# A change to a kernel

A Trainium2 kernel in raw Bass for eight cores. Each change is traced through the code before it is run; then its result is given, and at the end why.

## The inputs

From the reference program:

~~~python
kernel_name = 'mk_seq_preln_d1_jaxref_2048_523892'
def setup_inputs(seed: int = 0):
    np.random.seed(seed)
    _w = jnp.asarray
    def _L0_attn_setup():
        import jax, jax.numpy as jnp
        import numpy as np
        DIM = 2048
        N_HEAD = 16
        HEAD_DIM = DIM // N_HEAD
        key = jax.random.key(seed)
        k1, k2, k3 = jax.random.split(key, 3)
        B, N = (8, 4096)
        x = jax.random.normal(k1, (B, N, DIM), dtype=jnp.float32)
        w_qkv = jax.random.normal(k2, (3 * DIM, DIM), dtype=jnp.float32) * DIM ** (-0.5)
        w_proj = jax.random.normal(k3, (DIM, DIM), dtype=jnp.float32) * DIM ** (-0.5)
        return {'x': x, 'w_qkv': w_qkv, 'w_proj': w_proj}
    _L0_attn_in = _L0_attn_setup()
    def _L0_ffn_setup():
        import jax, jax.numpy as jnp
        import numpy as np
        LHS_BITS = 8
        RHS_BITS = 8
        def fake_quant(x, bits, axes):
            qmax = 2.0 ** (bits - 1) - 1.0
            amax = jnp.max(jnp.abs(x), axis=axes, keepdims=True)
            scale = jnp.where(amax > 0, amax / qmax, jnp.ones_like(amax))
            q = jnp.clip(jnp.round(x / scale), -qmax, qmax) * scale
            return x + jax.lax.stop_gradient(q - x)
        key = jax.random.key(seed)
        k1, k2, k3 = jax.random.split(key, 3)
        B, S, D, F = (4, 2048, 2048, 2048)
        x = jax.random.normal(k1, (B, S, D), dtype=jnp.float32)
        kernel = jax.random.normal(k2, (D, F), dtype=jnp.float32) * (1.0 / np.sqrt(D))
        bias = jax.random.normal(k3, (F,), dtype=jnp.float32) * 0.02
        return {'x': x, 'kernel': kernel, 'bias': bias}
    _L0_ffn_in = _L0_ffn_setup()
    _d = {
        "L0_attn_x": _L0_attn_in["x"],
        "L0_attn_w_qkv": _L0_attn_in["w_qkv"],
        "L0_attn_w_proj": _L0_attn_in["w_proj"],
        "L0_ffn_kernel": _L0_ffn_in["kernel"],
        "L0_ffn_bias": _L0_ffn_in["bias"],
    }
    _x0 = _d["L0_attn_x"]
    _d["L0_attn_x"] = jax.random.normal(jax.random.fold_in(jax.random.key(seed), 1), (1, 8192, 2048), dtype=_x0.dtype)
    del _x0
    return _d
~~~

## The kernel

This version passes the check below. Parts that the changes do not touch are left out, as marked.

~~~python
import numpy as np
import ml_dtypes
import concourse.bass as bass
import concourse.mybir as mybir
from concourse.bass_utils import run_bass_kernel_spmd
BF = ml_dtypes.bfloat16
F32 = mybir.dt.float32
BF16 = mybir.dt.bfloat16
F16 = mybir.dt.float16
I16 = mybir.dt.int16
I8 = mybir.dt.int8
AF = mybir.ActivationFunctionType
# ... lines 13 to 15 left out
NT, NC, NE, NG = 8, 16, 48, 32
# ... lines 17 to 21 left out
NW, NX = 6, 4
HEADE, SE0, NP = 4, 6, 18
TAILE = NE - SE0 - 2 * NP
VT = 6
JOBS = ([(e, 0) for e in range(HEADE)] + [(e, 1) for e in range(HEADE)]
# ... lines 27 to 29 left out
NJ = len(JOBS)
JIDX = {jb: j for j, jb in enumerate(JOBS)}
NH = 2 * SE0
NQ = NJ - TAILE
# ... lines 34 to 36 left out
YORD = ([(k, u) for u in range(4) for k in range(2)]
        + [(k, u) for k in range(2, NT) for u in range(4)])
YIDX = {ku: y for y, ku in enumerate(YORD)}
L0, LP = P0 + 5, 6
# ... lines 41 to 43 left out
def _qbank(j):
    if j >= NQ:
        return SLOTB[(j - NQ) % 3]
# ... lines 47 to 49 left out
QBANK = [_qbank(j) for j in range(NJ)]
QPREV = [max([i for i in range(j) if QBANK[i] == QBANK[j]], default=None)
         for j in range(NJ)]
# ... lines 53 to 60 left out
def prod(p, m):
    if p == 0 and m in (2, 5):
        return 1 if m == 2 else 2
    if m in (2, 5):
        return 7 * p - 5 + (4 if m == 2 else 5)
    o = {1: 1, 4: 2, 3: 3, 7: 6, 6: 7}[m]
    if p == NP - 1 and m in (7, 6):
        o -= 2
    return 2 + 7 * p + o
def panel_steps(p):
    return (0, 1) if p < 2 else (1 + (p % 3 == 0) + (p % 6 == 1), 1)
def build_program():
    nc = bass.Bass("TRN2", target_bir_lowering=False,
                   dynamic_dma_scratch_size=8192)
    d_xatt = nc.dram_tensor("x_att", [NL, D], F32, kind="ExternalInput").ap()
    d_xres = nc.dram_tensor("x_res", [NL, D], F32, kind="ExternalInput").ap()
    d_wqkv = nc.dram_tensor("wqkv", [128 * NE, D], F32, kind="ExternalInput").ap()
    d_wp = nc.dram_tensor("wp", [512, 8192], F32, kind="ExternalInput").ap()
# ... lines 79 to 84 stand in the diff
    d_ks = nc.dram_tensor("ks_spill", [1, D], F32).ap()
    d_bq = nc.dram_tensor("bq_spill", [1, D], F32).ap()
    BASE = 8448
    def A(name, shape, dt, offset):
        return nc.alloc_sbuf_tensor_at(name, shape, dt, offset=BASE + offset)
    aT = A("aT", [128, 16384], F16, offset=0)
    qT = A("qT", [128, 16384], BF16, offset=32768)
    kT = A("kT", [128, 16384], BF16, offset=65536)
    vT = A("vT", [128, 16384], BF16, offset=98304)
    wpq = [A(f"wpq{u}", [128, 8192], BF16,
             offset=131072 + 16384 * u if u < 3 else 188416) for u in range(4)]
    wqb = [A(f"wqb{i}", [128, 2048], BF16,
             offset=180224 + 4096 * i if i < NW else 98304 + 4096 * (i - NW))
           for i in range(NW + NX)]
    sA = {m: A(f"sA{m}", [128, 4096], F16, offset=o)
          for m, o in ((1, 131072), (6, 139264), (7, 147456))}
    wS = {m: A(f"wS{m}", [128, 1024], BF16, offset=o)
          for m, o in ((2, 155648), (5, 157696), (6, 159744), (7, 161792),
                       (1, 208896))}
    part = [A(f"part{i}", [128, 512], F32, offset=216800 + 2048 * i)
            for i in range(2)]
    Ebuf = [A(f"Ebuf{i}", [128, 512], BF16, offset=204800 + 1024 * i)
            for i in range(2)]
# ... lines 108 to 113 stand in the diff
              offset=(131072 + 8192 * t) if t < 6 else (65536 + 8192 * (t - 6)))
            for t in range(NT)]
    abuf = [A(f"abuf{i}", [128, 2048], F16, offset=81920 + 4096 * i)
            for i in range(4)]
    wkf = [A(f"wkf{i}", [128, 2048], F32, offset=163840 + 8192 * i)
           for i in range(2)]
    kqr = [A(f"kqr{i}", [128, 2048], I8, offset=212704 + 2048 * i)
           for i in range(2)]
    bia = A("bia", [128, 2048], F32, offset=65536)
    kM = A("kM", [128, 128], F32, offset=204800)
    kMT = A("kMT", [128, 128], F32, offset=205312)
    kE = A("kE", [128, 256], F32, offset=205824)
    kRow = A("kRow", [128, 256], F32, offset=206848)
    kSm = A("kSm", [128, 32], F32, offset=207872)
    hst = A("hst", [128, 256], F32, offset=204800)
    sT = qT
    xqT = A("xqT", [128, 16384], BF16, offset=32768)
    yI = A("yI", [128, 16384], I16, offset=32768)
    xr = A("xr", [128, 16384], F32, offset=65536)
    kq = [A(f"kq{u}", [128, 8192], BF16,
            offset=16384 if u == 0 else 131072 + 16384 * (u - 1))
          for u in range(4)]
    V8 = [A(f"V8{i}", [128, 2048], BF16, offset=4096 * i) for i in range(2)]
    zb = A("zb", [128, 2048], F32, offset=8192)
    qx = A("qx", [128, 2048], BF16, offset=180224)
    bqb = A("bqb", [128, 2048], F32, offset=0)
    ksb = A("ksb", [128, 2048], F32, offset=212704)
    tt = [A(f"tt{i}", [128, 2048], F32, offset=184320 + 8192 * i)
# ... lines 142 to 153 left out
    C_MV2 = [196 + 2 * t for t in range(8)]
    C_NMU = [212 + t for t in range(8)]
    C_RS2 = [220 + t for t in range(8)]
    C_AM = [228 + t for t in range(8)]
    C_SC = [287 + t for t in range(8)]
    C_RR = [244 + t for t in range(8)]
    C_SX = [252 + t for t in range(8)]
    C_YM = [260, 262]
    C_SY = [268 + t for t in range(8)]
    C_RY = [276 + t for t in range(8)]
    C_EPS = 284
# ... lines 165 to 170 stand in the diff
            sems[name] = nc.semaphore(name).__enter__()
            cnt[name] = 0
        return sems[name]
    def inc(instr, name, k=1):
        h = S_(name)
        instr.then_inc(h, k)
        cnt[name] += k
        return (name, cnt[name])
    def wt(eng, handle):
        eng.wait_ge(S_(handle[0]), handle[1])
    def xr_half(b, h):
        c0 = 8192 * h + 1024 * b
        return xr[:, c0:c0 + 1024]
    def xr_quarter(b, u):
        c0 = 8192 * (u // 2) + 1024 * b + 512 * (u % 2)
# ... lines 186 to 195 left out
    def qkv_dst(e, h):
        T = (qT, kT, vT)[e // 16]
# ... lines 198 to 208 left out
    def piece_cols(t):
        c0 = 96 + 32 * (t - VT)
# ... lines 211 to 220 left out
    def w_half(p, i, h):
        return wqb[wslot(pair_cols(p)[i])][:, 1024 * h:1024 * (h + 1)]
# ... lines 223 to 225 left out
    def wait_job_evac(eng, j):
        if j % 2 == 0:
            eng.wait_ge(S_("qEvV"), j // 2 + 1)
        else:
            eng.wait_ge(S_("qEvS"), j // 2 + 1)
    with nc.Block() as blk:
        @blk.sync
        def _(sync):
            for t in range(NT):
                inc(sync.dma_start(xbuf[t][:, :],
                                   d_xatt[128 * t:128 * (t + 1), :]),
                    f"xL{t}", 16)
                if t == 0:
# ... lines 239 to 244 stand in the diff
                "bL", 16)
            for ft in range(NC):
                if ft == 1:
                    sync.wait_ge(S_("bQ"), 1)
                    inc(sync.dma_start(d_bq[:, :], bia[0:1, :]), "bSt", 16)
                sync.wait_ge(S_("kQ"), ft + 1)
                if ft + 2 < NC:
                    inc(sync.dma_start(
                        wkf[ft % 2][:, :],
                        d_wk[128 * (ft + 2):128 * (ft + 3), :]),
                        f"kL{ft % 2}", 16)
                u, f4 = ft // 4, ft % 4
                inc(sync.dma_start(
                    d_kq[128 * u:128 * (u + 1), 2048 * f4:2048 * (f4 + 1)],
# ... lines 259 to 285 stand in the diff
                    sync.wait_ge(S_("yRg"), 1)
# ... lines 287 to 300 stand in the diff
                "bqL", 16)
# ... lines 302 to 317 stand in the diff
                sync.wait_ge(S_("yRq"), i + 1)
                inc(sync.dma_start(
                    d_out[128 * k:128 * (k + 1), c0:c1],
                    xr_cols(k, c0, c1)), "oS", 16)
            sync.wait_ge(S_("oS"), 16 * (NT + 4))
        @blk.gpsimd
        def _(g):
            def wq_load(e):
                inc(g.dma_start(wqb[wslot(e)][:, :],
                                d_wqkv[128 * e:128 * (e + 1), :]),
                    f"wL{wslot(e)}", 16)
# ... lines 329 to 345 left out
                h = inc(g.tensor_tensor(rs, m2[:, :, 1],
                                        cc(C_NHALF).broadcast_to([128, 4]),
                                        ALU.pow), "aRs4")
                wt(g, h)
                inc(g.tensor_tensor(nb, m2[:, :, 0], rs, ALU.mult), "aRs4")
            def w_sums(p):
                wait_pair_loaded(g, p)
                if p >= 1:
                    g.wait_ge(S_("sMM"), prod(p - 1, 5))
                inc(g.tensor_tensor(wS[2][:, :], w_half(p, 1, 0), w_half(p, 1, 1),
# ... lines 356 to 361 stand in the diff
                    g.wait_ge(S_("kSp1"), 128)
                    g.wait_ge(S_("qMM"), NJ)
                else:
                    g.wait_ge(S_("pMM"), 28 + u)
                inc(g.dma_start(kq[u][:, :], d_kq[128 * u:128 * (u + 1), :],
                                max_dma_last_dim=2048), f"kqL{u}", 16)
            g.wait_ge(S_("vNh"), 1)
            rstd(0)
            for e in range(NW):
                if e < 5:
# ... lines 372 to 379 left out
                wq_load(e)
            for e in range(2):
                g.wait_ge(S_("qMM"), JIDX[(e, 1)] + 1)
                wq_load(e + NW + NX)
            w_sums(0)
            for e in range(2, NW):
                g.wait_ge(S_("qMM"), JIDX[(e, 1)] + 1)
                wq_load(e + NW + NX)
            for p in range(1, NP + 1):
                if p < NP:
# ... lines 390 to 397 stand in the diff
            g.wait_ge(S_("sMM"), prod(NP - 1, 1))
            wp_load(0, 0)
            wp_load(0, 1)
            g.wait_ge(S_("sMM"), prod(NP - 1, 6))
            wp_load(0, 2)
            wp_load(0, 3)
            for i in range(4):
                wp_load(1, i)
            g.wait_ge(S_("kQ"), NC - 1)
            wp_load(2, 0)
# ... lines 408 to 416 left out
            for n in range(NG):
# ... lines 418 to 426 left out
            for y in range(4 * (NT - 1)):
# ... lines 428 to 430 left out
                inc(g.tensor_tensor(tt[k % 3][:, cs], tt[k % 3][:, cs], bqb[:, cs],
                                    ALU.add), "yB")
            k = NT - 2
# ... lines 434 to 438 left out
            inc(g.tensor_tensor(h1, h1, tt[k % 3][:, 1024:2048], ALU.add), "yRg")
        @blk.scalar
        def _(s):
# ... lines 442 to 445 left out
            def norm4(t):
                s.wait_ge(S_("aRs4"), 2 * (t - VT) + 2)
# ... lines 448 to 453 left out
            def at_evac(t):
                s.wait_ge(S_("aT"), 2 * t + 2)
                src = pH[1][:, :].rearrange("p (c n) -> p c n", c=8)
                inc(s.copy(at_dst(t, 1), src), "aEvS")
            def q_evac(j):
                e, h = JOBS[j]
                s.wait_ge(S_("qMM"), j + 1)
                if e < 16:
                    inc(s.activation(qkv_dst(e, h), qkv_src(j), AF.Copy,
                                     scale=SCALE), "qEvS" if j % 2 else "qEvV")
                else:
                    inc(s.copy(qkv_dst(e, h), qkv_src(j)), "qEvS")
            def c_early(p):
# ... lines 467 to 470 left out
                s.wait_ge(S_("sMM"), prod(p, 4))
                inc(s.activation(qkv_dst(e2, 0), bank_src(st + 1), AF.Copy,
                                 scale=pair_scale(p)), "sC21")
                s.wait_ge(S_("sMM"), prod(p, 3))
                inc(s.activation(qkv_dst(e1, 1), bank_src(st + 2), AF.Copy,
                                 scale=pair_scale(p)), "sC12")
            def m2_copy(p):
                s.wait_ge(S_("sMM"), prod(p, 2))
                if p >= 2:
                    s.wait_ge(S_("sC22"), p - 1)
# ... lines 481 to 491 left out
                inc(i, "sEx")
            def mask(g):
                if g == 0:
                    s.wait_ge(S_("cN"), 16)
                    s.wait_ge(S_("sT"), NP)
                if g == 1:
                    s.wait_ge(S_("sC11"), NP)
                if g >= 2:
                    s.wait_ge(S_("sEx"), g - 1)
                inc(s.copy(pF[3 + g % 2].rearrange("p (j n) -> p j n", j=4),
# ... lines 502 to 514 stand in the diff
                    s.wait_ge(S_("lMu"), b + 1)
                    if b >= 1:
                        s.wait_ge(S_("lQ"), 2 * b)
                inc(s.activation(zb[:, cs], xr_half(b, h), AF.Identity,
                                 bias=cc(C_NMU[b])), "lC")
            def l_rstd(b):
                h = inc(s.activation(cc(C_RS2[b]), cc(C_MV2[b] + 1), AF.Ln,
                                     bias=cc(C_EPS)), "sS")
                wt(s, h)
                inc(s.activation(cc(C_RS2[b]), cc(C_RS2[b]), AF.Exp,
                                 scale=-0.5), "lRs")
# ... lines 526 to 554 left out
            for p in range(NP):
                c_early(p)
                if p + 1 < NP:
                    m2_copy(p + 1)
            for j in range(NH + 1, NQ, 2):
                q_evac(j)
                if j >= NQ - 3:
                    mask((j - NQ + 3) // 2)
            for sl in range(NS + 2):
                if 1 <= sl <= TAILE and (NQ + sl - 1) % 2 == 1:
                    q_evac(NQ + sl - 1)
                b, r = (sl - L0) // LP, (sl - L0) % LP
                if 0 <= b < NT:
                    if r < 2:
                        l_center(b, r)
                    if 3 <= r < 5:
                        l_round(b, r - 3)
                if sl < NG:
                    exps(sl)
                if 2 <= sl < NG + 2:
                    st_evac(sl - 2)
                if sl < NG and sl % 4 == 3:
                    xres_load(sl // 4)
                if sl + 2 < NG:
# ... lines 579 to 584 stand in the diff
                if r >= 8 and r % 4 == 0 and r // 4 < NT - 1:
                    y_round(r // 4)
            k = NT - 1
            s.wait_ge(S_("yS"), NT)
            for c0, c1 in LASTC[1:]:
                cs = slice(c0, c1)
                inc(s.activation(y_int(k)[:, cs], tt[k % 3][:, cs], AF.Relu,
                                 scale=cc(C_RY[k])), "yQ")
        @blk.vector
        def _(v):
            def stats(t):
# ... lines 596 to 604 left out
                inc(v.tensor_scalar(cc(C_MV[t] + 1), cc(C_MV[t] + 1), EPS, None,
                                    ALU.add), "aVar")
# ... lines 607 to 614 left out
            def stats4(t):
# ... lines 616 to 636 left out
                h1 = inc(v.tensor_scalar(m2[0:32, :, 1], m2[0:32, :, 1], EPS, None,
                                         ALU.add), "vS")
# ... lines 639 to 644 left out
            def x_transp(t):
                for i in range(4):
                    v.wait_ge(S_("aN4"), 4 * (t - VT) + i + 1)
                    inc(v.transpose(piece_dst(t, i),
                                    abuf[t % 4][:, 512 * i:512 * (i + 1)]), "aTd")
            def at_evac(t, both=False):
                v.wait_ge(S_("aT"), 2 * t + 1)
                src = pH[0][:, :].rearrange("p (c n) -> p c n", c=8)
                inc(v.tensor_copy(at_dst(t, 0), src), "aEvV")
                if both:
                    v.wait_ge(S_("aT"), 2 * t + 2)
                    src = pH[1][:, :].rearrange("p (c n) -> p c n", c=8)
                    inc(v.tensor_copy(at_dst(t, 1), src), "aEvS")
            def q_evac(j):
                e, h = JOBS[j]
                v.wait_ge(S_("qMM"), j + 1)
                if e < 16:
                    inc(v.tensor_scalar(qkv_dst(e, h), qkv_src(j), SCALE, None,
                                        ALU.mult), "qEvV")
                else:
                    inc(v.tensor_copy(qkv_dst(e, h), qkv_src(j)), "qEvV")
# ... lines 666 to 670 left out
            def bias_quant():
# ... lines 672 to 677 left out
                h = inc(v.tensor_scalar(bia[:, :], bia[:, :],
                                        cc(C_KR), MAGIC, ALU.mult, ALU.add),
# ... lines 680 to 737 left out
            def x_sum(m):
# ... lines 739 to 743 left out
                out, i0, i1, op = {
                    1: (sA[1][:, :], a11, a22, ALU.add),
                    6: (sA[6][:, :], a11, a12, ALU.add),
                    7: (sA[7][:, :], a21, a22, ALU.add),
                    4: (a21, a21, a11, ALU.subtract),
                    3: (a12, a12, a22, ALU.subtract)}[m]
                inc(v.tensor_tensor(out, i0, i1, op), "vSx")
            def x_back(h):
                a11, a21, a12, a22 = (aT[:, 4096 * i:4096 * (i + 1)]
                                      for i in range(4))
                v.wait_ge(S_("sMM"), prod(NP - 1, 3 if h else 4))
                if h:
                    inc(v.tensor_tensor(a12, a12, a22, ALU.add), "vXb")
                else:
                    inc(v.tensor_tensor(a21, a21, a11, ALU.add), "vXb")
            def w_diffs(p):
# ... lines 760 to 767 stand in the diff
                                    ALU.subtract), "wSd")
            def m5_add(p):
                v.wait_ge(S_("sMM"), prod(p, 5))
                v.wait_ge(S_("sE2"), p + 1)
                inc(v.scalar_tensor_tensor(
                    part[p % 2][:, :], pF[3 * (p % 2) + 2][:, :], pair_scale(p),
                    part[p % 2][:, :], ALU.mult, ALU.add), "sWp")
            def m1_sub(p):
                v.wait_ge(S_("sMM"), prod(p, 1))
                v.wait_ge(S_("sWp"), p + 1)
                inc(v.scalar_tensor_tensor(
                    part[p % 2][:, :], pF[3 * (p % 2)][:, :], pair_scale(p),
                    part[p % 2][:, :], ALU.mult, ALU.subtract), "sT")
            def c_late(p, i):
                e1, e2 = pair_cols(p)
                if i == 0:
                    if e1 == 16:
                        v.wait_ge(S_("bSt"), 16)
                    v.wait_ge(S_("sMM"), prod(p, 7))
                    v.wait_ge(S_("sT"), p + 1)
                    inc(v.scalar_tensor_tensor(
                        qkv_dst(e1, 0), bank_src(3 * (p % 2) + 1), pair_scale(p),
                        part_src(p), ALU.mult, ALU.add), "sC11")
                else:
                    v.wait_ge(S_("sMM"), prod(p, 6))
                    inc(v.scalar_tensor_tensor(
                        qkv_dst(e2, 1), bank_src(3 * (p % 2) + 2), pair_scale(p),
                        part_src(p), ALU.mult, ALU.add), "sC22")
# ... lines 796 to 800 left out
                    ALU.max, negate=True), "vMx")
            def a_recip(g):
                v.wait_ge(S_("sEx"), g + 1)
                if g >= 2:
                    v.wait_ge(S_("gNm"), g - 1)
                inc(v.reciprocal(cc(C_RD[g % 2], 4), cc(C_DEN[g % 2], 4)),
                    "vRc")
            def a_transp(g):
                v.wait_ge(S_("gNm"), g + 1)
                if g == 0:
                    v.wait_ge(S_("kRs"), 16 * NC)
# ... lines 812 to 817 stand in the diff
                    v.wait_ge(S_(f"xrL{b}"), 16)
                xq4 = xr_quarter(b, u)
                h = inc(v.tensor_tensor(xq4, pF[SLOTB[(P0 + 4 * b + u) % 3]][:, :], xq4,
                                        ALU.add), "pEv")
                wt(v, h)
                return inc(v.bn_stats(cc(C_BN2[b % 2] + 6 * u, 6), xq4), "vS")
            def l_mean(b, h):
                wt(v, h)
                h = inc(v.bn_aggr(cc(C_MV2[b], 2), cc(C_BN2[b % 2], 24)), "vS")
                wt(v, h)
                inc(v.tensor_scalar(cc(C_NMU[b]), cc(C_MV2[b]), -1.0, None,
# ... lines 829 to 834 left out
            def l_scale(b, h0, h1):
                wt(v, h0)
                wt(v, h1)
                h = inc(v.tensor_tensor(cc(C_AM[b]), cc(C_AM[b]),
                                        cc(C_AM[b] + 8), ALU.max), "vS")
                wt(v, h)
                scale_of(cc(C_AM[b]), cc(C_SC[b]), cc(C_RR[b]), "lR")
                v.wait_ge(S_("lRs"), b + 1)
                inc(v.tensor_tensor(cc(C_SX[b]), cc(C_SC[b]), cc(C_RS2[b]),
                                    ALU.mult), "lSx")
# ... lines 845 to 852 stand in the diff
                y = YIDX[(k, u)]
                v.wait_ge(S_("yMM"), y + 1)
                if u == 0:
                    v.wait_ge(S_("lSx"), k + 1)
                if k == 0 and u == 0:
                    v.wait_ge(S_("ksL"), 16)
                cs = slice(512 * u, 512 * (u + 1))
                return inc(v.scalar_tensor_tensor(
                    tt[k % 3][:, cs], pF[y % 4][:, :], cc(C_SX[k]),
                    ksb[:, cs], ALU.mult, ALU.mult), "yEv")
            def y_bias(h, cs):
                wt(v, h)
                t7 = tt[(NT - 1) % 3][:, cs]
                return inc(v.tensor_tensor(t7, t7, bqb[:, cs], ALU.add), "vS")
# ... lines 867 to 872 left out
            def y_add_half(k):
                v.wait_ge(S_("yZ"), k + 1)
                h0 = xr_half(k, 0)
                inc(v.scalar_tensor_tensor(h0, y_int(k)[:, 0:1024], cc(C_SY[k]), h0,
                                           ALU.mult, ALU.add), "yR")
            def y_add(k):
                v.wait_ge(S_("yZ"), k + 1)
                inc(v.scalar_tensor_tensor(xr_tile(k), halves(y_int(k)),
                                           cc(C_SY[k]), xr_tile(k), ALU.mult,
                                           ALU.add), "yR")
# ... lines 883 to 904 left out
            v.wait_ge(S_("qEvV"), 2)
# ... lines 906 to 914 left out
            for p in range(NP):
# ... lines 916 to 921 left out
                if p + 1 < NP:
# ... lines 923 to 933 left out
            for j in range(NH, NQ):
# ... lines 935 to 939 left out
            for sl in range(NS + 1):
                if sl < NG:
                    row_max(sl)
                if 1 <= sl <= NG:
                    a_transp(sl - 1)
                f = sl - 1
                if 0 <= f < TAILE and (NQ + f) % 2 == 0:
                    q_evac(NQ + f)
                if P0 <= f < Y0:
                    b, u = (f - P0) // 4, (f - P0) % 4
# ... lines 950 to 955 stand in the diff
                    if f > Y0 and YORD[f - Y0 - 1][1] == 3:
                        y_scale(YORD[f - Y0 - 1][0])
                    if k == NT - 1:
                        h_ev = y_bias(h_ev, slice(512 * u, 512 * (u + 1)))
                    if k == NT - 1 and u >= 1:
                        if u == 1:
                            wt(v, h_ev)
                            h_y0 = inc(v.reduce_max(
                                cc(C_YM[k % 2] + 1), tt[k % 3][:, 0:1024], AX.X),
                                "vS")
# ... lines 966 to 970 left out
                if sl < NG:
                    a_recip(sl)
                b, r = (sl - L0) // LP, (sl - L0) % LP
                if 0 <= b < NT:
                    if r == 1:
                        h_l0 = l_max(b, 0)
                    elif r == 2:
                        l_scale(b, h_l0, l_max(b, 1))
                    elif r >= 4:
                        l_quant(b, r - 4)
                r = sl - Y0 - 7
                if r in (3, 4):
                    y_add(r - 3)
                if r >= 8 and r % 4 == 0 and r // 4 < NT - 2:
                    y_add(r // 4)
                if sl == NS - 2:
                    y_add_half(NT - 2)
            k = NT - 1
            for h2, (f0, f1) in enumerate(LASTF):
# ... lines 990 to 996 left out
                v.wait_ge(S_("yMM"), 4 * NT + h2)
# ... lines 998 to 1011 left out
            for i, (c0, c1) in enumerate(LASTC):
# ... lines 1013 to 1020 left out
                inc(v.scalar_tensor_tensor(xp, y_int(k)[:, c0:c1], cc(C_SY[k]), xp,
                                           ALU.mult, ALU.add), "yRq")
        @blk.tensor
        def _(tn):
            def a_transpose(t):
                tn.wait_ge(S_("aN"), t + 1)
                for hb in range(2):
                    if t >= 1:
                        tn.wait_ge(S_("aEvV" if hb == 0 else "aEvS"), t)
                    for j in range(8):
                        c = 8 * hb + j
                        tr = tn.transpose(pH[hb][:, 128 * j:128 * (j + 1)],
                                          abuf[t % 4][:, 128 * c:128 * (c + 1)],
                                          ident[:, :])
                    inc(tr, "aT")
            def q_part(j, c0, c1):
                e, h = JOBS[j]
                if c0 == 0:
# ... lines 1039 to 1042 left out
                    if j == NH:
                        tn.wait_ge(S_("sT"), NP - 1)
                    elif j == NH + 1:
                        tn.wait_ge(S_("sC11"), NP - 1)
                    elif j == NH + 2:
                        tn.wait_ge(S_("sC22"), NP - 1)
                    elif j == NQ + 2:
                        tn.wait_ge(S_("sC22"), NP)
                for c in range(c0, c1):
                    if c == NC // 2 and j in (NH, NQ):
# ... lines 1053 to 1060 left out
            def q_tiles(j, t0, t1, a=0, b=NC):
# ... lines 1062 to 1065 left out
                if 4 * h + t1 <= VT:
                    tn.wait_ge(S_("aEvV"), 4 * h + t1)
                    tn.wait_ge(S_("aEvS"), 4 * h + t1)
                else:
                    tn.wait_ge(S_("aTd"), 4 * (4 * h + t1 - VT))
# ... lines 1071 to 1076 left out
                if t1 == 4 and b == NC:
                    inc(mm, "qMM")
            def product(p, m):
                st = 3 * (p % 2)
                a11, x4, x3, a22 = (aT[:, 4096 * i:4096 * (i + 1)]
                                    for i in range(4))
                w, x, bank = {
                    2: (wS[2][:, :], a11, st + 1), 5: (wS[5][:, :], a22, st + 2),
                    1: (wS[1][:, :], sA[1][:, :], st),
                    4: (w_half(p, 1, 1), x4, st + 1),
                    3: (w_half(p, 0, 0), x3, st + 2),
# ... lines 1088 to 1106 stand in the diff
                        wait_job_evac(tn, (5, 11)[p])
                        tn.wait_ge(S_("vSx"), 1)
                elif m == 4:
                    wait_pair_loaded(tn, p)
                    tn.wait_ge(S_("sE2"), p + 1)
                    if p == 0:
                        tn.wait_ge(S_("vSx"), 4)
                elif m == 3:
                    tn.wait_ge(S_("sWp"), p + 1)
# ... lines 1116 to 1122 stand in the diff
                first = m in (2, 5, 1)
                for c in range(NC // 2):
                    mm = tn.matmul(pF[bank][:, :], w[:, 128 * c:128 * (c + 1)],
                                   x[:, 512 * c:512 * (c + 1)],
                                   start=first and c == 0, stop=c == NC // 2 - 1,
                                   skip_group_check=not first)
                inc(mm, "sMM")
            def scores(g):
                if g == 0:
                    tn.wait_ge(S_("qEvV"), NQ // 2)
                    tn.wait_ge(S_("qEvS"), NQ // 2)
                    tn.wait_ge(S_("sC11"), NP)
                    tn.wait_ge(S_("sC21"), NP)
                if g == 16:
                    tn.wait_ge(S_("qEvV"), NJ // 2)
                    tn.wait_ge(S_("qEvS"), NJ // 2)
                    tn.wait_ge(S_("sC12"), NP)
                    tn.wait_ge(S_("sC22"), NP)
                tn.wait_ge(S_("sMk"), g + 1)
                for j in range(4):
                    out = pF[3 + g % 2][:, 128 * j:128 * (j + 1)]
                    c0 = 512 * g + 128 * j
# ... lines 1145 to 1154 stand in the diff
                    cs = slice(128 * j, 128 * (j + 1))
                    c0 = 512 * (g % 4) + 128 * j
                    mm = tn.matmul(pF[2][:, cs],
                                   V8[(g // 4) % 2][:, c0:c0 + 128],
                                   aTT[g % 2][:, cs], start=True, stop=True)
                inc(mm, "tO")
            def p_part(b, u, c0, c1):
                f = P0 + 4 * b + u
                if c0 == 0:
                    if u == 0:
                        tn.wait_ge(S_("sSt"), 4 * b + 3)
                    if b == 0:
                        tn.wait_ge(S_(f"wpL{u}"), 64)
                    if f - 3 < P0:
                        wait_job_evac(tn, NQ + f - 3)
                    else:
                        tn.wait_ge(S_("pEv"), f - 3 - P0 + 1)
                for m in range(c0, c1):
                    if u == 0 and m == 12:
                        tn.wait_ge(S_("sSt"), 4 * b + 4)
                    mm = tn.matmul(pF[SLOTB[f % 3]][:, :],
                                   sT[:, 2048 * b + 128 * m:
                                      2048 * b + 128 * (m + 1)],
                                   wpq[u][:, 512 * m:512 * (m + 1)],
                                   start=(m == 0), stop=(m == NC - 1))
                if c1 == NC:
                    inc(mm, "pMM")
            def y_part(k, u, c0, c1):
# ... lines 1183 to 1189 stand in the diff
                        tn.wait_ge(S_("pEv"), 32)
                    if y == 0:
                        tn.wait_ge(S_("pEv"), 31)
                        tn.wait_ge(S_("sSt"), NG)
                        tn.wait_ge(S_("sEx"), NG)
                    if y >= 4:
                        tn.wait_ge(S_("yEv"), y - 3)
                w = kq[u].rearrange("p (f c n) -> p c f n", f=4, c=NC, n=128)
                for c in range(c0, c1):
                    mm = tn.matmul(pF[y % 4][:, :],
                                   xqT[:, 2048 * k + 128 * c:
# ... lines 1201 to 1205 left out
            def y_last():
                k, u = NT - 1, 3
                w = kq[u].rearrange("p (f c n) -> p c f n", f=4, c=NC, n=128)
                for h, (f0, f1) in enumerate(LASTF):
                    if h == 0:
                        tn.wait_ge(S_("yEv"), 4 * NT - 4)
                    elif h == 1:
                        tn.wait_ge(S_("sEx"), NG)
                    else:
                        tn.wait_ge(S_("pEv"), 32)
                    for c in range(NC):
                        mm = tn.matmul(pF[3 + h][:, 0:128 * (f1 - f0)],
                                       xqT[:, 2048 * k + 128 * c:
# ... lines 1219 to 1261 left out
            for p in range(NP):
# ... lines 1263 to 1265 left out
                if p + 1 < NP:
                    product(p + 1, 2)
                    product(p + 1, 5)
                product(p, 7)
                product(p, 6)
            for j in range(NH, NQ):
                q_part(j, 0, NC)
            for sl in range(NS):
                if 1 <= sl < NG:
                    scores(sl)
                for half in range(2):
# ... lines 1277 to 1282 stand in the diff
                        p_part((sl - P0) // 4, (sl - P0) % 4, c0, c1)
                    elif sl < NS - 1:
                        y_part(*YORD[sl - Y0], c0, c1)
                    elif half == 0:
                        y_last()
                    if half == 1 and 2 <= sl <= NG + 1:
                        av(sl - 2)
    return nc
_CACHE = {}
def _host_inputs(L0_attn_x, L0_attn_w_qkv, L0_attn_w_proj, L0_ffn_kernel,
                 L0_ffn_bias):
    x = np.ascontiguousarray(np.asarray(L0_attn_x, dtype=np.float32)[0])
    Wqkv = np.asarray(L0_attn_w_qkv, dtype=np.float32)
    Wqkv = np.ascontiguousarray(
        Wqkv.reshape(NE, 128, 4, NC, 32).transpose(0, 2, 4, 3, 1)).reshape(128 * NE, D)
    Wp = np.asarray(L0_attn_w_proj, dtype=np.float32).reshape(4, 512, NC, 128)
    Wp = np.ascontiguousarray(Wp.transpose(0, 3, 2, 1)).reshape(512, 8192)
    Wk = np.asarray(L0_ffn_kernel, dtype=np.float32).reshape(NC, 128, NC, 128)
    Wk = np.ascontiguousarray(Wk.transpose(2, 1, 3, 0)).reshape(D, D)
# ... lines 1302 to 1307 stand in the diff
    neg = m.astype(BF)
    a2 = np.arange(2)
    a4 = np.arange(4)
    a8 = np.arange(8)
    a16 = np.arange(16)
    toks = (128 * a8[:, None, None] + a16[None, :, None]
            + 16 * a8[None, None, :]).reshape(-1)
    in_maps, rows_all = [], []
    for k in range(8):
        rows = (a16[None, None, :, None] * 512 + 64 * k
                + 8 * a8[:, None, None, None] + 2 * a4[None, :, None, None]
                + a2[None, None, None, :]).reshape(-1)
        rows_all.append(rows)
        xa = x[1024 * k + toks]
        xa = np.concatenate([
            xa[:128 * VT].reshape(128 * VT, 4, NC, 32).transpose(0, 2, 1, 3).reshape(
                128 * VT, D),
            xa[128 * VT:].reshape(NT - VT, 4, 32, 4, 512).transpose(
                0, 3, 2, 1, 4).reshape(128 * (NT - VT), D)])
        in_maps.append({
# ... lines 1328 to 1334 stand in the diff
    in_maps, rows_all = _host_inputs(L0_attn_x, L0_attn_w_qkv, L0_attn_w_proj,
                                     L0_ffn_kernel, L0_ffn_bias)
    if "p" not in _CACHE:
        _CACHE["p"] = build_program()
    res = run_bass_kernel_spmd(_CACHE["p"], in_maps, core_ids=list(range(8)))
    out = np.empty((1, 8192, 2048), dtype=np.float32)
    for k in range(8):
        out[0, rows_all[k]] = res.results[k]["out"]
    return out
~~~

## The check

Each version is built for the chip and then run in the instruction-level simulator with its race detector on. The run must end, and the outputs must be finite and agree with the reference within bounds. A version can fail by a data race, a semaphore race, a deadlock, NaN or inf, wrong values, a read of memory that it has not written, or a refusal by the build. The simulator fills memory that was never written with NaN and refuses most reads of bytes that still belong to an earlier tile.

## Change 1, to the kernel above

~~~diff
--- before.py
+++ after.py
@@ -79,6 +79,7 @@
     d_wk = nc.dram_tensor("wk", [D, D], F32, kind="ExternalInput").ap()
     d_bias = nc.dram_tensor("bias", [1, D], F32, kind="ExternalInput").ap()
     d_ident = nc.dram_tensor("ident", [128, 128], F16, kind="ExternalInput").ap()
+    d_idb = nc.dram_tensor("idb", [128, 128], BF16, kind="ExternalInput").ap()
     d_neg = nc.dram_tensor("neg", [128, 128], BF16, kind="ExternalInput").ap()
     d_out = nc.dram_tensor("out", [NL, D], F32, kind="ExternalOutput").ap()
     d_kq = nc.dram_tensor("kq_spill", [512, 8192], I8).ap()
@@ -108,6 +109,7 @@
     aTT = [A(f"aTT{i}", [128, 512], BF16, offset=206848 + 1024 * i)
            for i in range(2)]
     ident = A("ident", [128, 128], F16, offset=210944)
+    idb = A("idb", [128, 128], BF16, offset=210944)
     neg = A("neg", [128, 128], BF16, offset=211200)
     cols = A("cols", [128, 312], F32, offset=211456)
     xbuf = [A(f"xbuf{t}", [128, 2048], F32,
@@ -165,6 +167,8 @@
     C_NHALF = 285
     pF = [nc.alloc_psum_tensor(f"pF{i}", [128, 512], F32) for i in range(6)]
     pH = [nc.alloc_psum_tensor(f"pH{i}", [128, 1024], F16) for i in range(2)]
+    pV = pH[0][:, :].bitcast(BF16)
+    pL = pH[1][:, :].bitcast(BF16)
     sems, cnt = {}, {}
     def S_(name):
         if name not in sems:
@@ -239,6 +243,7 @@
                     inc(sync.dma_start(ident[:, :], d_ident[:, :]), "cL", 16)
             inc(sync.dma_start(neg[:, :], d_neg[:, :]), "cN", 16)
             sync.wait_ge(S_("qMM"), 8)
+            inc(sync.dma_start(idb[:, :], d_idb[:, :]), "cI", 16)
             inc(sync.dma_start(wkf[0][:, :], d_wk[0:128, :]), "kL0", 16)
             inc(sync.dma_start(wkf[1][:, :], d_wk[128:256, :]), "kL1", 16)
             inc(sync.dma_start(bia[:, :], d_bias.partition_broadcast(128)),
@@ -259,27 +264,6 @@
                     kqr[ft % 2][:, :]), f"kSp{ft % 2}", 16)
                 inc(sync.dma_start(d_ks[:, 128 * ft:128 * (ft + 1)],
                                    kRow[0:1, 0:128]), "kRs", 16)
-            def v_transpose(b):
-                if b == 0:
-                    sync.wait_ge(S_("qEvV"), NQ // 2)
-                    sync.wait_ge(S_("qEvS"), NQ // 2)
-                    sync.wait_ge(S_("sC11"), NP)
-                    sync.wait_ge(S_("sC21"), NP)
-                elif b == 4:
-                    sync.wait_ge(S_("qEvV"), NJ // 2)
-                    sync.wait_ge(S_("qEvS"), NJ // 2)
-                    sync.wait_ge(S_("sC12"), NP)
-                    sync.wait_ge(S_("sC22"), NP)
-                if b >= 2:
-                    sync.wait_ge(S_("tO"), 4 * b - 4)
-                inc(sync.dma_start_transpose(
-                    V8[b % 2].rearrange("p (c n) -> p c n", c=NC),
-                    vT[:, 2048 * b:2048 * (b + 1)]), f"vT{b}", 16)
-            def l_transpose(b):
-                sync.wait_ge(S_("lQ"), 2 * b + 2)
-                inc(sync.dma_start_transpose(
-                    xqT[:, 2048 * b:2048 * (b + 1)].rearrange(
-                        "p (c n) -> p c n", c=NC), qx[:, :]), f"lT{b}", 16)
             def out_store(k):
                 sync.wait_ge(S_("yR"), k + 1)
                 if k == NT - 2:
@@ -287,14 +271,6 @@
                 inc(sync.dma_start(
                     d_out[128 * k:128 * (k + 1), :].rearrange(
                         "p (h c) -> p h c", h=2), xr_tile(k)), "oS", 16)
-            for b in range(5):
-                v_transpose(b)
-            l_transpose(0)
-            v_transpose(5)
-            v_transpose(6)
-            l_transpose(1)
-            v_transpose(7)
-            l_transpose(2)
             sync.wait_ge(S_("tO"), NG)
             sync.wait_ge(S_("bSt"), 16)
             inc(sync.dma_start(bqb[:, :], d_bq.partition_broadcast(128)),
@@ -302,16 +278,7 @@
             sync.wait_ge(S_("kRs"), 16 * NC)
             inc(sync.dma_start(ksb[:, :], d_ks.partition_broadcast(128)),
                 "ksL", 16)
-            l_transpose(3)
-            l_transpose(4)
-            out_store(0)
-            l_transpose(5)
-            out_store(1)
-            l_transpose(6)
-            out_store(2)
-            out_store(3)
-            l_transpose(7)
-            for k in range(4, NT - 1):
+            for k in range(NT - 1):
                 out_store(k)
             k = NT - 1
             for i, (c0, c1) in enumerate(LASTC):
@@ -356,6 +323,10 @@
                                     ALU.add), "wSg")
                 inc(g.tensor_tensor(wS[5][:, :], w_half(p, 0, 0), w_half(p, 0, 1),
                                     ALU.add), "wSg")
+                if p >= 1:
+                    g.wait_ge(S_("sMM"), prod(p - 1, 1))
+                inc(g.tensor_tensor(wS[1][:, :], w_half(p, 0, 0), w_half(p, 1, 1),
+                                    ALU.add), "wSg")
             def kq_load(u):
                 if u == 0:
                     g.wait_ge(S_("kSp0"), 128)
@@ -390,8 +361,8 @@
                     w_sums(p)
                 e = NW + NX + NW + 2 * (p - 3)
                 if p >= 3 and e < NE:
-                    g.wait_ge(S_("wSg"), 2 * p)
-                    g.wait_ge(S_("wSd"), 3 * p)
+                    g.wait_ge(S_("wSg"), 3 * p)
+                    g.wait_ge(S_("wSd"), 2 * p)
                     g.wait_ge(S_("sMM"), prod(p - 1, 3))
                     wq_load(e)
                     wq_load(e + 1)
@@ -502,13 +473,16 @@
                            neg[:, :].unsqueeze(1).broadcast_to([128, 4, 128])), "sMk")
             def xres_load(b):
                 s.wait_ge(S_("tS"), 4 * b + 4)
-                s.wait_ge(S_(f"vT{b}"), 16)
+                s.wait_ge(S_("vP"), 2 * b + 2)
                 inc(s.dma_start(
                     xr_tile(b), d_xres[128 * b:128 * (b + 1), :].rearrange(
                         "p (h c) -> p h c", h=2)), f"xrL{b}", 16)
             def st_evac(g):
                 s.wait_ge(S_("tO"), g + 1)
                 inc(s.copy(sT[:, 512 * g:512 * (g + 1)], pF[2][:, :]), "sSt")
+            def lt_evac(n):
+                s.wait_ge(S_("lT"), n + 1)
+                inc(s.copy(xqT[:, 1024 * n:1024 * (n + 1)], pL), "lE")
             def l_center(b, h):
                 cs = slice(1024 * h, 1024 * (h + 1))
                 if h == 0:
@@ -579,6 +553,9 @@
                     mask(sl + 2)
                 if 0 <= b < NT and r == 0:
                     l_rstd(b)
+                b2, r2 = (sl - L0 - 6) // LP, (sl - L0 - 6) % LP
+                if 0 <= b2 < NT and r2 < 2:
+                    lt_evac(2 * b2 + r2)
                 r = sl - Y0 - 5
                 if r in (3, 4):
                     y_round(r - 3)
@@ -760,8 +737,6 @@
                 wait_pair_loaded(v, p)
                 if p >= 1:
                     v.wait_ge(S_("sMM"), prod(p - 1, 6))
-                inc(v.tensor_tensor(wS[1][:, :], w_half(p, 0, 0), w_half(p, 1, 1),
-                                    ALU.add), "wSd")
                 inc(v.tensor_tensor(wS[6][:, :], w_half(p, 1, 0), w_half(p, 0, 0),
                                     ALU.subtract), "wSd")
                 inc(v.tensor_tensor(wS[7][:, :], w_half(p, 0, 1), w_half(p, 1, 1),
@@ -812,6 +787,13 @@
                 if g >= 2:
                     v.wait_ge(S_("tO"), g - 1)
                 inc(v.transpose(aTT[g % 2][:, :], Ebuf[g % 2][:, :]), "vTr")
+            def v8_evac(m):
+                v.wait_ge(S_("vP"), m + 1)
+                if m >= 4:
+                    v.wait_ge(S_("tO"), 2 * m - 6)
+                inc(v.tensor_copy(
+                    V8[(m // 2) % 2][:, 1024 * (m % 2):1024 * (m % 2) + 1024],
+                    pV), "vE")
             def p_evac(b, u):
                 v.wait_ge(S_("pMM"), 4 * b + u + 1)
                 if u == 0:
@@ -845,8 +827,8 @@
             def l_quant(b, h):
                 cs = slice(1024 * h, 1024 * (h + 1))
                 v.wait_ge(S_("lZ"), 2 * b + h + 1)
-                if b >= 1 and h == 0:
-                    v.wait_ge(S_(f"lT{b - 1}"), 16)
+                if b >= 1:
+                    v.wait_ge(S_("lT"), 2 * b - 1 + h)
                 inc(v.tensor_scalar(qx[:, cs], zb[:, cs], MAGIC, None,
                                     ALU.subtract), "lQ")
             def y_evac(k, u):
@@ -950,6 +932,8 @@
                     h_bn = p_evac(b, u)
                     if u == 3:
                         l_mean(b, h_bn)
+                if sl < NG and sl % 2 == 1:
+                    v8_evac(sl // 2)
                 if Y0 <= f < NS - 1:
                     k, u = YORD[f - Y0]
                     h_ev = y_evac(k, u)
@@ -1088,19 +1072,19 @@
                     7: (wS[7][:, :], sA[7][:, :], st + 1),
                     6: (wS[6][:, :], sA[6][:, :], st + 2)}[m]
                 if m == 2:
-                    tn.wait_ge(S_("wSg"), 2 * p + 1)
+                    tn.wait_ge(S_("wSg"), 3 * p + 1)
                     if p >= 2:
                         tn.wait_ge(S_("sC11"), p - 1)
                     else:
                         wait_job_evac(tn, (6, 9)[p])
                 elif m == 5:
-                    tn.wait_ge(S_("wSg"), 2 * p + 2)
+                    tn.wait_ge(S_("wSg"), 3 * p + 2)
                     if p >= 2:
                         tn.wait_ge(S_("sC22"), p - 1)
                     else:
                         wait_job_evac(tn, (7, 10)[p])
                 elif m == 1:
-                    tn.wait_ge(S_("wSd"), 3 * p + 1)
+                    tn.wait_ge(S_("wSg"), 3 * p + 3)
                     if p >= 2:
                         tn.wait_ge(S_("sT"), p - 1)
                     else:
@@ -1116,7 +1100,7 @@
                     if p == 0:
                         tn.wait_ge(S_("vSx"), 5)
                 elif m == 7:
-                    tn.wait_ge(S_("wSd"), 3 * p + 3)
+                    tn.wait_ge(S_("wSd"), 2 * p + 2)
                     tn.wait_ge(S_("sC21"), p + 1)
                 else:
                     tn.wait_ge(S_("sC12"), p + 1)
@@ -1145,10 +1129,30 @@
                     mm = tn.matmul(out, qT[:, c0:c0 + 128], kT[:, c0:c0 + 128],
                                    start=False, stop=True, skip_group_check=True)
                 inc(mm, "tS")
+            def v_transpose(m):
+                if m == 0:
+                    tn.wait_ge(S_("cI"), 16)
+                    tn.wait_ge(S_("aEvV"), VT)
+                else:
+                    tn.wait_ge(S_("vE"), m)
+                for j in range(8):
+                    c0 = 1024 * m + 128 * j
+                    tr = tn.transpose(pV[:, 128 * j:128 * (j + 1)],
+                                      vT[:, c0:c0 + 128], idb[:, :])
+                inc(tr, "vP")
+            def l_transpose(n):
+                tn.wait_ge(S_("lQ"), n + 1)
+                if n >= 1:
+                    tn.wait_ge(S_("lE"), n)
+                for j in range(8):
+                    c0 = 1024 * (n % 2) + 128 * j
+                    tr = tn.transpose(pL[:, 128 * j:128 * (j + 1)],
+                                      qx[:, c0:c0 + 128], idb[:, :])
+                inc(tr, "lT")
             def av(g):
                 tn.wait_ge(S_("vTr"), g + 1)
-                if g % 4 == 0:
-                    tn.wait_ge(S_(f"vT{g // 4}"), 16)
+                if g % 2 == 0:
+                    tn.wait_ge(S_("vE"), g // 2 + 1)
                 if g >= 1:
                     tn.wait_ge(S_("sSt"), g)
                 for j in range(4):
@@ -1183,7 +1187,7 @@
                 y = YIDX[(k, u)]
                 if c0 == 0:
                     if u == 0:
-                        tn.wait_ge(S_(f"lT{k}"), 16)
+                        tn.wait_ge(S_("lE"), 2 * k + 2)
                     if k == 0:
                         tn.wait_ge(S_(f"kqL{u}"), 16)
                     if y == 1:
@@ -1277,6 +1281,11 @@
                     c0, c1 = 8 * half, 8 * half + 8
                     if sl == 0 and half == 1:
                         scores(0)
+                    if half == 1 and sl < NG and sl % 2 == 1:
+                        v_transpose(sl // 2)
+                    b2, r2 = (sl - L0 - 5) // LP, (sl - L0 - 5) % LP
+                    if half == 1 and 0 <= b2 < NT and r2 < 2:
+                        l_transpose(2 * b2 + r2)
                     if sl < P0:
                         q_part(NQ + sl, c0, c1)
                     elif sl < Y0:
@@ -1302,6 +1311,7 @@
     biasr = np.ascontiguousarray(
         np.asarray(L0_ffn_bias, dtype=np.float32).reshape(1, D))
     ident = np.eye(128, dtype=np.float16)
+    idb = np.eye(128).astype(BF)
     m = np.full((128, 128), -1e30, dtype=np.float32)
     tok = 2 * (np.arange(128) // 32) + np.arange(128) % 2
     m[tok[:, None] == tok[None, :]] = 0.0
@@ -1328,7 +1338,7 @@
             "x_att": np.ascontiguousarray(xa),
             "x_res": np.ascontiguousarray(x[rows]),
             "wqkv": Wqkv, "wp": Wp, "wk": Wk, "bias": biasr,
-            "ident": ident, "neg": neg,
+            "ident": ident, "idb": idb, "neg": neg,
         })
     return in_maps, rows_all
 def kernel(L0_attn_x, L0_attn_w_qkv, L0_attn_w_proj, L0_ffn_kernel, L0_ffn_bias):
~~~

### Trace

1. The diff, hunk by hunk.
 - New DRAM input `d_idb`, with host `idb` bf16 and an `in_maps` entry.
 - SBUF `idb` at 210944, the same 256 bytes as `ident`.
 - `pV`, `pL`: bf16 views of `pH[0]`, `pH[1]`.
 - Sync: loads `idb` after `qMM` 8 (`cI`); loses its `v_transpose`, `l_transpose` and their waits; the `out_store` calls become one loop.
 - Gpsimd: `wS[1]` moves here from vector, so `wSg` is 3 per panel and `wSd` 2; the load waits and `product` waits are renumbered.
 - Scalar: `xres_load` waits on `vP`; new `lt_evac` (`lT` to `lE`).
 - Vector: new `v8_evac` (`vP` to `vE`); `l_quant` waits on a counting `lT`.
 - PE: new `v_transpose(m)` and `l_transpose(n)`; `av` waits on `vE`, `y_part` on `lE`.

2. `idb` over `ident`. Could a transpose still read `ident` when the DMA lands? `ident` is read by `a_transpose` for tiles below `VT = 6`. The DMA waits `qMM` 8. The visible start of `JOBS` is four h=0 jobs and then four h=1 jobs, so the eighth job needs the second-half tiles of `aT`, which contain tiles 4 and 5. The Trainium skill's TensorE page says matmuls complete in program order. The PE's only other reads of these bytes are as `idb`, after `cI` 16 in `v_transpose(0)`. 210944 + 256 = 211200, where `neg` starts. This closes.

3. Legality of the new transposes. Input `vT` and `qx` are bf16, `idb` is bf16, output `pV` and `pL` are bf16 views. The skill's PSUM page says transposes write the input dtype. Eight blocks of 128 at 2 bytes are 2048 bytes, one bank, and each run is even. The reads are by vector and scalar, which can reach PSUM.

4. `wS[1]` on gpsimd. `w_sums(p)` adds three increments: 2, 5, then 1. `product(p, 2)` waits 3p+1, `5` waits 3p+2, `1` waits 3p+3. `wSd` then holds 6 and 7, and m=7 waits 2p+2. Rewriting `wS[1]` waits `prod(p - 1, 1)`, which is its last reader. Can that block the PE? `product(p, 2)` needs only the first sum of `w_sums(p)`, which is issued before the new wait. For slot reuse, `wSg >= 3 * p` and `wSd >= 2 * p` cover panels 0 to p-1. This closes.

5. V path, data written. `v_transpose(0)` is at `sl` 1. `scores(0)` at `sl` 0 on the same queue has already waited `qEvV`/`qEvS` NQ//2, `sC11` and `sC21`. The second half of `vT` starts at column 8192, m=8, `sl` 17, after `scores(16)` waited NJ//2, `sC12`, `sC22`. The removed sync waits are thus covered. `aEvV >= VT` protects the old contents of `pH[0]`.

6. V path, counts. `v8_evac(m)` runs at vector slot 2m+1 and the PE transposes m in its slot 2m+1. `v_transpose(m)` waits `vE` m, from vector slot 2m-1. The V8 overwrite replaces batch m-4, used by `av(2m-8)` and `av(2m-7)`, so `tO >= 2 * m - 6` is exact. `av(g)` for even g waits g//2+1, which is given in slot g+1, one before `av`'s slot g+2. At the last, m=15: slot 31, `tO` 24, already given by `av(23)` in slot 25. `xres_load(0)` at scalar slot 3 waits `vP` 2, given by `v_transpose(1)` in PE slot 3, half 1. One of scalar's earlier needs in that slot is `st_evac(1)`, `tO` 2 from `av(1)`, after `v_transpose(1)` on the PE, so this one does not turn back on itself there.

7. L path, `l_quant` and `qx`. `l_quant(b, h)` at vector slots L0+6b+4 and +5 feeds `l_transpose(2b)` at PE slot L0+6b+5 and `l_transpose(2b+1)` at L0+6b+6. Reuse of a `qx` half waits `lT` 2b-1+h, the transpose of the same half of b-1. This is exact.

8. L path, `pL` reuse. `l_transpose(n)` waits `tn.wait_ge(S_("lE"), n)` for n >= 1. Who gives it, and in which slot? `lt_evac` is called with `b2, r2 = (sl - L0 - 6) // LP, ...`. So `lt_evac(2b)` is in scalar slot L0+6b+6, the very slot number of `l_transpose(2b+1)` on the PE. Does anything ahead of it on scalar in that slot need something behind the transpose on the PE?

9. Numbers. The line defining `P0` is left out, but `TAILE` = 48 - 6 - 36 = 6, and `if sl < P0: q_part(NQ + sl, ...)` must issue exactly the NJ - NQ = 6 tail jobs, so P0 = 6 and L0 = 11.
 - PE, `sl` 16, half 1: `(16 - 16) // 6` = 0, r2 = 0, `l_transpose(0)`. It waits `lQ` 1 only; `lT` becomes 1.
 - PE, `sl` 17, half 1: `v_transpose(8)`, then r2 = 1, `l_transpose(1)`, waiting `lE >= 1`. Behind it stand `p_part` and, last in the half, `av(15)`, which brings `tO` to 16.
 - Scalar, `sl` 16: `(16 - 17) // 6` = -1, no `lt_evac`.
 - Scalar, `sl` 17: `exps(17)`, then `if 2 <= sl < NG + 2: st_evac(sl - 2)`, which is `st_evac(15)` with `s.wait_ge(S_("tO"), 16)`. After it come `mask(19)`, then `lt_evac(0)`, the first increment of `lE`.

10. The cycle. PE at `l_transpose(1)` waits for `lE` 1. `lE` has a single source, `lt_evac`, on scalar behind `st_evac(15)`. `st_evac(15)` waits for `tO` 16. `tO` counts one per `av`, and `av(15)` is on the PE behind `l_transpose(1)`. Could `tO` already be 16? Before slot 17 the PE has issued `av(0)` to `av(14)`, 15 increments. Could the engines pass the waits? The PE queue may only pull weight loads ahead, and ScalarE is strict FIFO per the skill; neither can bring `av(15)` or `lt_evac(0)` past a blocked wait. Another P0 up to 6 would shift the slot but leave it within 2..33, so the shape is the same.

11. Remaining places. `lT` and `vP` are counted in order by the PE alone. The `out_store` calls wait `yR` as before. `xqT` shares bytes with `sT`, but `lt_evac(0)` comes after `lQ`, hence after `pEv` of batch 0, so its old reader `p_part` is done. `y_part` with u=0 waits `lE` 2k+2, the number of half-tiles needed.

12. Weighing. Steps 2 to 7 close. Step 10 is a two-engine cycle fixed by program order, met on every schedule at slot 17. The build has no evident objection to the new operands, so the forecast is that the run stops with PE and scalar waiting on each other.

Verdict before the run: it deadlocks (chance of passing: 3 in 100).

### Result

The version deadlocked.

~~~text
DeadlockException: Deadlock detected!
simulate(): machine quiescent with 5 timeline(s) still parked — deadlock:
  Core 0: PE waits for ACT, ACT waits for PE.
  Core 0: PE is stuck at I-5588 (EventSemaphore, just before kernel.py:1149): lE (Sem193) is 0 and must be >= 1. ACT I-1048 (TensorCopy, kernel.py:485) would add 1, but comes 8 instructions after I-1040, where ACT is stuck; 15 more instructions would add to it.
  Core 0: ACT is stuck at I-1040 (EventSemaphore, just before kernel.py:482): tO (Sem121) is 15 and must be >= 16. PE I-5610 (Matmult, kernel.py:1161) would add 1, but comes 22 instructions after I-5588, where PE is stuck; 16 more instructions would add to it.
  Core 0: DVE is stuck at I-2469 (EventSemaphore, just before kernel.py:773): tS (Sem180) is 18 and must be >= 19. PE I-5615 (Matmult, kernel.py:1129) would add 1, but comes 27 instructions after I-5588, where PE is stuck; 13 more instructions would add to it.
  Core 0: PL is stuck at I-561 (EventSemaphore, just before kernel.py:387): vRc (Sem149) is 18 and must be >= 19. DVE I-2484 (Reciprocal, kernel.py:781) would add 1, but comes 15 instructions after I-2469, where DVE is stuck; 13 more instructions would add to it.
  Core 0: SP is stuck at I-200 (EventSemaphore, just before kernel.py:276): tO (Sem121) is 15 and must be >= 32. PE I-5610 (Matmult, kernel.py:1161) would add 1, but comes 22 instructions after I-5588, where PE is stuck; 16 more instructions would add to it.
~~~

## Trying a fix

Step 10 found this. PE at I-5588 is `l_transpose(1)` with `lE` 0 of 1. ACT at I-1040 is `st_evac(15)` with `tO` 15 of 16, ahead of `lt_evac(0)`. The `tO` source I-5610 is `av(15)`. The DVE, PL and SP stops follow.

~~~diff
--- before.py
+++ after.py
@@ -1284,7 +1284,4 @@
                     if half == 1 and sl < NG and sl % 2 == 1:
                         v_transpose(sl // 2)
-                    b2, r2 = (sl - L0 - 5) // LP, (sl - L0 - 5) % LP
-                    if half == 1 and 0 <= b2 < NT and r2 < 2:
-                        l_transpose(2 * b2 + r2)
                     if sl < P0:
                         q_part(NQ + sl, c0, c1)
@@ -1297,4 +1294,7 @@
                     if half == 1 and 2 <= sl <= NG + 1:
                         av(sl - 2)
+                    b2, r2 = (sl - L0 - 5) // LP, (sl - L0 - 5) % LP
+                    if half == 1 and 0 <= b2 < NT and r2 < 2:
+                        l_transpose(2 * b2 + r2)
     return nc
 _CACHE = {}
~~~

With `l_transpose` behind `av`, `av(15)` brings `tO` to 16, ScalarE passes `st_evac(15)` and `mask(19)`, and `lt_evac(0)` gives `lE` 1. Every later batch has the same order. The last half-tile is evacuated in scalar slot 60, before `y_part(7, 0)` in slot 66, and no count changes. The risk is a race that the stop hid, such as one over `ksb` after the sync waits were removed; it weighs less than the closed cycle. Chance of passing: 87 in 100.

The patched version passed the check.

The run confirms that PE and ACT get past slot 17 and that no fault hidden behind the stop appears, the feared `ksb` race included; the patched version was not run on a chip. It cures the fault, and both waits stand. It gives up starting `l_transpose` ahead of that half's `p_part` or `y_part`, and of its `av` where there is one. `v_transpose` needs no such move, since its `vE` comes from two slots back. The forecast's slots 60 and 66 rest on the deduced P0.

## Why change 1 failed

The deciding rule comes from the code and the message: a wait cannot be met by an increment that stands, on another engine, behind a wait for work queued after the first wait. In the starting kernel the DMA queue did these transposes, so PE waited for no evacuation of them. A chip would likely hang too (not run): the Trainium skill calls ScalarE's queue strict FIFO and says matmuls keep program order.

The trace in hindsight. The forecast was right, and steps 8 to 10 decided it. Step 9 lists ACT's slot 17 without `l_center(1, 0)` and `l_rstd(1)`, which does not touch the cycle. Its P0 = 6 was deduced, since that line is left out; the message's count for `tO` agrees with it. Step 2 rested on left-out lines for which tiles call `a_transpose` and for other reads of `ident`. The patched version keeps the lines of steps 2 to 7 and passed, so those closings held in the simulator.

To carry over. When a transpose moves from a DMA queue to PE with an evacuation on another engine, write out one slot of both queues in order, and check that no evacuation PE waits for stands behind a wait for work PE issues later.
